# A change to a kernel

A Trainium2 kernel in raw Bass. Each change is traced through the code before it is run; then its result is given, and at the end why.

## The inputs

The reference program's inputs, by name, type and shape:

~~~text
x: float32 [4, 512, 512]
ctx_2048: float32 [4, 512, 512]
g_xattn: float32 [2]
g_ffn: float32 [2]
L0_xattn_w: float32 [512]
L0_xattn_u: float32 [512]
L0_ffn_w1: float32 [2048, 512]
L0_ffn_w2: float32 [2048, 512]
L0_ffn_w3: float32 [512, 2048]
L1_xattn_wq: float32 [512, 512]
L1_xattn_bq: float32 [512]
L1_xattn_wkv: float32 [1024, 512]
L1_xattn_bkv: float32 [1024]
L1_xattn_wp: float32 [512, 512]
L1_xattn_bp: float32 [512]
L1_ffn_gamma: float32 [512]
L1_ffn_W: float32 [512, 512]
~~~

## The kernel

This version passes the check below. Parts that the changes do not touch are left out, as marked.

~~~python
from contextlib import ExitStack
import concourse.bass as bass
from concourse import mybir
F32 = mybir.dt.float32
F16 = mybir.dt.float16
ALU = mybir.AluOpType
ACT = mybir.ActivationFunctionType
AX = mybir.AxisListType
P = 128
BATCH, SEQ, D = 4, 512, 512
TOK = BATCH * SEQ // P
TB = SEQ // P
DB = D // P
FF = 2048
FB = FF // P
FC = FF // 512
GS = 64
NG = 512 // GS
HEADS, DH = 16, 32
HG = P // DH
SCALE = DH ** -0.5
RND = 12582912.0
XUP = 1024.0
WUP = 256.0
LN_EPS = 1e-5
def up_to(eng, sem, value):
    if isinstance(value, int) and value <= 0:
        return
    eng.wait_ge(sem, value)
class Chain:
    def __init__(self, eng, sem):
        self.eng, self.sem, self.base, self.n = eng, sem, 0, 0
    def link(self, ins):
        ins.then_inc(self.sem, 1)
        self.n += 1
        self.eng.wait_ge(self.sem, self.base + self.n)
    def turn(self, per_turn, k):
        self.before, self.per_turn = self.base + self.n, per_turn
        self.base, self.n = self.before + per_turn * k, 0
    def turns_over(self, turns):
        assert self.n == self.per_turn, (self.n, self.per_turn)
        self.base, self.n = self.before + turns * self.per_turn, 0
def flamingo_kernel(nc, x, ctx_2048, g_xattn, g_ffn, w, u, w1, w2, w3, wq, bq, wkv, bkv, wp, bp, gamma, wl, out):
    stack = ExitStack()
    with stack:
        def sb(name, shape, dt):
            return stack.enter_context(nc.sbuf_tensor(name, shape, dt))
        def sem(name):
            return stack.enter_context(nc.semaphore(name))
# ... lines 50 to 58 left out
        X = sb("X", [P, TOK, D], F32)
        WQT = sb("WQT", [P, DB, D], F16)
        WPT = sb("WPT", [P, DB, D], F16)
        WLT = sb("WLT", [P, DB, D], F16)
        id32 = sb("id32", [P, P], F32)
        id16 = sb("id16", [P, P], F16)
        ones = sb("ones", [P, P], F32)
# ... lines 66 to 70 left out
        W_, U_, BQ, BK = vec[:, 0:4], vec[:, 4:8], vec[:, 8:12], vec[:, 12:16]
        TG = vec[:, 16:20]
        NWP, UP = vec[:, 20:24], vec[:, 24:28]
        DEC, US, UM = vec[:, 28:32], vec[:, 32:36], vec[:, 36:40]
        ABSM, SWQP, RWQP = vec[:, 40:48], vec[:, 48:56], vec[:, 56:64]
        vrows = sb("vrows", [4 * DB, P], F32)
        ffs = sb("ffs", [P, 16], F32)
        PART, MEAN = ffs[:, 0:4], ffs[:, 4:8]
# ... lines 79 to 87 left out
        A = sb("A", [P, 24576], F16)
# ... lines 89 to 95 left out
        NB = 51200
        B = sb("B", [P, NB], F16)
        used = [0]
        def part(count, dt, pat=None, **kw):
            n16 = count * (2 if dt == F32 else 1)
            a = B[:, used[0]:used[0] + n16]
            used[0] += n16
            assert used[0] <= NB, used[0]
            if dt == F32:
                a = a.bitcast(F32)
            return a.rearrange(pat, **kw) if pat else a
        WKVH = part(DB * 2 * D, F16, "p (k c) -> p k c", k=DB)
        WKVL = part(DB * 2 * D, F16, "p (k c) -> p k c", k=DB)
        CTX = part(TB * D, F32, "p (t d) -> p t d", t=TB)
        XN = part(TB * D, F32, "p (t d) -> p t d", t=TB)
        VT = part(DB * SEQ, F32, "p (k s) -> p k s", k=DB)
        CH = part(DB * SEQ, F16, "p (k s) -> p k s", k=DB)
        CL = part(DB * SEQ, F16, "p (k s) -> p k s", k=DB)
# ... lines 114 to 116 left out
        E = [T32[:, 0, :], T32[:, 1, :]]
        ER, FT, EV, SUMW, SUMV, IOTA, UE, UEV = (T32[:, n, :] for n in range(2, 10))
        YT = part(512, F32)
        JUNK = part(512, F32)
        KF = part(512, F32)
        KHL = [part(2 * 512, F16, "p (h s) -> p h s", h=2) for _ in range(2)]
        VO = [part(512, F32) for _ in range(2)]
# ... lines 124 to 128 left out
        PXN, PT, PD = part(512, F32), part(512, F32), part(512, F32)
        PHL = part(1024, F16, "p (h d) -> p h d", h=2)
        XQT = [part(1024, F16, "p (n t) -> p n t", t=P) for _ in range(2)]
# ... lines 132 to 136 left out
        HT = [part(1024, F16, "p (n t) -> p n t", t=P) for _ in range(FC)]
        gsm = part(64, F32, "p (n g) -> p n g", g=NG)
        KS = A[:, 0:8192].rearrange("p (h s) -> p h s", h=HEADS)
        QS = A[:, 8192:16384].rearrange("p (h s) -> p h s", h=HEADS)
        PR = [A[:, 16384 + 1024 * n:16384 + 1024 * (n + 1)].bitcast(F32) for n in range(8)]
        used[0] = 0
        VB = part(TB * D, F32, "p (t d) -> p t d", t=TB)
        NMX = part(16, F32, "p (t j) -> p t j", t=TB)
        NHL = part(32, F16, "p (t h j) -> p t h j", t=TB, h=2)
        CT = part(512, F16)
        OT, SM = part(512, F32), part(512, F32)
        RDEN = part(16, F32)
        sc3 = part(64, F32, "p (n t) -> p n t", t=TB)
        QM, QSC, QR = (sc3[:, n, :] for n in range(3))
        OM, OSC, OR, OST, FV, FR, ZM, ZAM, ZR, ZSC = (sc3[:, n, 0:2] for n in range(3, 13))
        at = used[0]
        QALL = part(BATCH * 2 * DB * SEQ, F16, "p (b h k s) -> p b h k s", b=BATCH, h=2, k=DB)
        over = used[0]
        LX = part(TB * D, F32, "p (t d) -> p t d", t=TB)
        LI = part(TB * D, F16, "p (t d) -> p t d", t=TB)
        LT = part(DB * SEQ, F16, "p (k s) -> p k s", k=DB)
        SXB = part(512, F32)
        DIAG = part(512, F32, "p (t r) -> p t r", t=TB)
        QF = [part(512, F32) for _ in range(2)]
        used[0] = over
        OALL = part(TOK * D, F32, "p (t d) -> p t d", t=TOK)
        used[0] = at
        OI = part(2 * D, F16, "p (t d) -> p t d", t=2)
        OIT = part(2 * D, F16, "p (n t) -> p n t", t=P)
        RO = part(2 * D, F32, "p (t d) -> p t d", t=2)
        Z = part(2 * D, F32, "p (t d) -> p t d", t=2)
        ZI = part(2 * D, F16, "p (t d) -> p t d", t=2)
        ZT = part(2 * D, F16, "p (n t) -> p n t", t=P)
        k_dram = nc.dram_tensor("k_parts", (BATCH, 2, D, SEQ), F16, kind="Internal").ap()
        v_dram = nc.dram_tensor("v_rows", (BATCH, SEQ, D), F32, kind="Internal").ap()
        bank = [stack.enter_context(nc.psum_tensor(f"bank{n}", [P, 512], F32)) for n in range(8)]
# ... lines 173 to 195 left out
        d_done, hi_done, lo_done, hT_ps, hT_out = sem("d_done"), sem("hi_done"), sem("lo_done"), sem("hT_ps"), sem("hT_out")
        down_ps, down_read, ff_done = sem("down_ps"), sem("down_read"), sem("ff_done")
        area_free = sem("area_free")
        st3, rstd3, qs3, rnd3, li3, diag3 = sem("st3"), sem("rstd3"), sem("qs3"), sem("rnd3"), sem("li3"), sem("diag3")
        lt_ps, lt_out, sx_ps, sx_out, qp_ps = sem("lt_ps"), sem("lt_out"), sem("sx_ps"), sem("sx_out"), sem("qp_ps")
        qf_ready, q_hi, q_lo = sem("qf_ready"), sem("q_hi"), sem("q_lo")
        kv_in, q_in = [sem(f"kv_in{g}") for g in range(DB)], [sem(f"q_in{g}") for g in range(DB)]
        ks_ones, row_ps, row_max, c_parts, c_ps, ct_ready, c_in = (
            sem("ks_ones"), sem("row_ps"), sem("row_max"), sem("c_parts"), sem("c_ps"), sem("ct_ready"), sem("c_in"))
        st_ps, exp_done, pv_tile, ot_ready, sm_ready = sem("st_ps"), sem("exp_done"), sem("pv_tile"), sem("ot_ready"), sem("sm_ready")
        o_ps, s_ps, den_ready, o_norm = sem("o_ps"), sem("s_ps"), sem("den_ready"), sem("o_norm")
        osc_ready, o_rounded, oi_ready, oi_ps, oit_out = sem("osc_ready"), sem("o_rounded"), sem("oi_ready"), sem("oi_ps"), sem("oit_out")
        w_ps, ro_ready, ro_bias, x3_ready, st4, f_ready = sem("w_ps"), sem("ro_ready"), sem("ro_bias"), sem("x3_ready"), sem("st4"), sem("f_ready")
        zs_ready, z_rounded, zi_ready, zi_ps, zt_out = sem("zs_ready"), sem("z_rounded"), sem("zi_ready"), sem("zi_ps"), sem("zt_out")
        z_ps, z_added = sem("z_ps"), sem("z_added")
        out_done = sem("out_done")
        NSMALL = 9
        T_GROUPS = ([(wkv_hi, WKVH, g) for g in range(4)] + [(wkv_lo, WKVL, g) for g in range(4)]
                    + [(ints[n].rearrange("p k d -> p (k d)"), t, g) for n, t in enumerate((WQT, WPT, WLT)) for g in range(2)])
# ... lines 215 to 217 left out
        UNITS = TOK // 2
        LAG = 3
        def pipeline(eng, step):
            for s in range(LAG):
                step(s, lambda u: 0 <= u < UNITS)
            with eng.Fori(LAG, UNITS) as s:
                step(s, lambda u: True)
            for s in range(UNITS, UNITS + LAG):
                step(s, lambda u: 0 <= u < UNITS)
        def batches(eng, turn_):
            turn_(0, True, False)
            with eng.Fori(1, BATCH - 1) as b:
                turn_(b, False, False)
            turn_(BATCH - 1, False, True)
        def following(b, g):
            return (b, g + 1) if g < DB - 1 else (b + 1, 0)
        def preceding(b, g):
            return (b, g - 1) if g else (b - 1, DB - 1)
        def scaled_count(x, n, more=0):
            return x * n + more
        block = stack.enter_context(nc.Block())
        @block.sync
        def _(sp):
# ... lines 241 to 254 left out
            def pieces(b, k):
                s = b * DB + k
                if isinstance(s, int):
                    up_to(sp, signs, s - 1)
                    up_to(sp, abs_done, s - 1)
                else:
                    sp.wait_ge(signs, s - 1)
                    sp.wait_ge(abs_done, s - 1)
                dst = wst[k % 2]
                for n, frm in enumerate((w1_rows[s], w2_rows[s], w3_rows[b][:, k * 512:k * 512 + 512])):
                    sp.dma_start(dst[:, n, :], frm).then_inc(piece_in[k % 2], 16)
            def stores(b, k):
                s = b * DB + k
                up_to(sp, key_hi, s + 1)
                up_to(sp, key_lo, s + 1)
                sp.dma_start(k_dram[b].rearrange("h (k p) s -> k p h s", p=P)[k], KHL[k % 2]).then_inc(k_out[k % 2], 16)
                up_to(sp, val_sb, s + 1)
                sp.dma_start(v_dram[b].rearrange("(t p) d -> t p d", p=P)[k], VO[k % 2]).then_inc(v_out[k % 2], 16)
            def mix(b, last):
                pieces(b, 0)
                pieces(b, 1)
                if not last:
                    sp.wait_ge(vT_ps, DB * b + DB)
                    sp.dma_start(CTX, ctx_rows[b + 1]).then_inc(ctx_in, 16)
                stores(b, 0)
                pieces(b, 2)
                stores(b, 1)
                pieces(b, 3)
                stores(b, 2)
                stores(b, 3)
# ... lines 285 to 291 left out
            sp.wait_ge(area_free, 1)
            def load_kv(b, g, first):
                if not first:
                    sp.wait_ge(pv_tile, ((b - 1) * DB + g + 1) * TB)
                for slot, part_ in ((0, 0), (1, 0), (2, 1)):
                    sp.dma_start(KS[DH * slot:DH * slot + DH, HG * g:HG * g + HG, :],
                                 k_dram[b][part_, g * P:g * P + P, :].rearrange("(j p) s -> p j s", p=DH)
                                 ).then_inc(kv_in[g], 16)
                sp.dma_start(VB[:, :, g * P:g * P + P],
                             v_dram[b].rearrange("(t p) d -> p t d", p=P)[:, :, g * P:g * P + P]).then_inc(kv_in[g], 16)
            def load_q(b, g):
                sp.wait_ge(q_hi, b * DB + g + 1)
                sp.wait_ge(q_lo, b * DB + g + 1)
                for slot, part_ in ((0, 0), (1, 1), (2, 0)):
                    for j in range(HG):
                        sp.dma_start(QS[DH * slot:DH * slot + DH, HG * g + j, :],
                                     QALL[DH * j:DH * j + DH, bass.ds(b, 1), part_, g, :].rearrange("p a s -> p (a s)")
                                     ).then_inc(q_in[g], 16)
            def send_c(b, g):
                sp.wait_ge(ct_ready, b * DB + g + 1)
                for h in range(2):
                    sp.dma_start(QS[96 + h:97 + h, HG * g:HG * g + HG, :], CT[HG * h:HG * h + HG, :]).then_inc(c_in, 16)
            for g in range(DB):
                load_kv(0, g, True)
            for g in range(DB):
                load_q(0, g)
            send_c(0, 0)
            def feed(b, first, last):
                for g in range(DB):
                    at_b, at_g = (b, DB - 1) if g == 0 else (b + 1, g - 1)
                    if not (first and g == 0 or last and g > 0):
                        load_kv(at_b, at_g, False)
                        load_q(at_b, at_g)
                    if not (last and g == DB - 1):
                        send_c(*following(b, g))
            batches(sp, feed)
            def store(s, live):
                if live(s - LAG):
                    u = s - LAG
                    sp.wait_ge(z_added, u + 1)
                    sp.dma_start(out_rows[:, bass.ds(u * 2, 2), :], X[:, bass.ds(u * 2, 2), :]).then_inc(out_done, 16)
# ... lines 333 to 335 left out
        def _(pool):
            step = Chain(pool, pool_step)
            for t in (id32, id16):
                step.link(nc.gpsimd.memset(t[:, :], 0.0))
                nc.gpsimd.affine_select(out=t[:, :], in_=t[:, :], compare_op=ALU.not_equal, fill=1.0, base=0,
                                        pattern=[[-1, P]], channel_multiplier=1).then_inc(consts_set, 1)
            nc.gpsimd.memset(ones[:, :], 1.0).then_inc(consts_set, 1)
            nc.gpsimd.memset(eps[:, 0:4], LN_EPS)
            nc.gpsimd.memset(eps[:, 4:8], 1e-6)
# ... lines 345 to 388 left out
            def prep(i):
                pool.wait_ge(st2, i + 1)
                step.link(nc.gpsimd.tensor_tensor(rs1[:, 0:1], mv1[:, 0, 1:2], eps[:, 0:1], ALU.add))
                nc.gpsimd.tensor_tensor(rs1[:, 0:1], rs1[:, 0:1], half[:, 0:1], ALU.pow).then_inc(rstd2, 1)
            def prep_lo(i):
                pool.wait_ge(xhl, i + 1)
                pool.wait_ge(xhi, i + 1)
                up_to(pool, xT_ps, i)
                nc.gpsimd.tensor_tensor(PHL[:, 1, :], PD, PHL[:, 0, :], ALU.subtract).then_inc(xlo, 1)
            def lo_part(c, q):
                pool.wait_ge(d_done, c + 1)
                pool.wait_ge(hi_done, c + 1)
                up_to(pool, hT_ps, c - 1)
                nc.gpsimd.tensor_tensor(HLb[q][:, 1, :], Db[q], HLb[q][:, 0, :], ALU.subtract).then_inc(lo_done, 1)
            prep(0)
            prep_lo(0)
            def tiles(k, last):
                for a in range(2):
                    i = 2 * k + a
                    more = not (last and a == 1)
                    for j in range(FC):
                        if more and j == 0:
                            prep(i + 1)
                        if more and j == 1:
                            prep_lo(i + 1)
                        lo_part(FC * i + j, j % 2)
# ... lines 415 to 420 left out
            pool.wait_ge(area_free, 1)
            nc.gpsimd.memset(KS[96:98, :, :], 1.0).then_inc(ks_ones, 1)
            pool.wait_ge(ks_ones, 1)
            def rstd(b):
                pool.wait_ge(st3, b + 1)
                step.link(nc.gpsimd.tensor_tensor(rs1[:, :], mv1[:, :, 1], eps[:, 0:TB], ALU.add))
                nc.gpsimd.tensor_tensor(rs1[:, :], rs1[:, :], half[:, 0:TB], ALU.pow).then_inc(rstd3, 1)
# ... lines 428 to 431 left out
            def out_step(s, live):
# ... lines 433 to 435 left out
                if live(s - 1):
# ... lines 437 to 442 left out
                    rows = X[:, bass.ds(u * 2, 2), :]
                    nc.gpsimd.tensor_tensor(rows, rows, RO, ALU.add).then_inc(x3_ready, 1)
            pipeline(pool, out_step)
        @block.scalar
        def _(act):
# ... lines 448 to 513 left out
            def prep_hi(i):
                act.wait_ge(xhl, i + 1)
                up_to(act, xT_ps, i)
                nc.scalar.copy(PHL[:, 0, :], PD).then_inc(xhi, 1)
            def prep_out(i, q):
                act.wait_ge(xT_ps, i + 1)
                up_to(act, b_ps, FC * (i - 1))
                nc.scalar.copy(XQT[q].rearrange("p n t -> p (n t)"), bank16[7]).then_inc(xT_out, 1)
            def silu(c, q):
                act.wait_ge(a_ps, c + 1)
                up_to(act, h_done, c - 1)
                nc.scalar.activation(SAb[q], bank[q][:, :], ACT.Silu, scale=SA).then_inc(silu_done, 1)
            def round_up(c, q):
                act.wait_ge(t_done, c + 1)
                nc.scalar.activation(Tb[q], Tb[q], ACT.Copy, bias=RND).then_inc(u_done, 1)
            def high(c, q):
                act.wait_ge(d_done, c + 1)
                up_to(act, hT_ps, c - 1)
                nc.scalar.copy(HLb[q][:, 0, :], Db[q]).then_inc(hi_done, 1)
            def turned_out(c, q):
                act.wait_ge(hT_ps, c + 1)
                up_to(act, down_ps, c - 3)
                nc.scalar.copy(HT[q].rearrange("p n t -> p (n t)"), bank16[4 + q % 2]).then_inc(hT_out, 1)
            prep_hi(0)
            prep_out(0, 0)
            def tiles(k, first, last):
                for a in range(2):
                    i = 2 * k + a
                    more = not (last and a == 1)
                    for j in range(FC):
                        c = FC * i + j
                        n = FC * a + j
                        silu(c, j % 2)
                        if not (first and n < 1):
                            high(c - 1, (j + 1) % 2)
                        round_up(c, j % 2)
                        if not (first and n < 2):
                            turned_out(c - 2, (j + 2) % FC)
                        if more and j == 1:
# ... lines 553 to 563 left out
            def rounding(b):
                act.wait_ge(qs3, b + 1)
                for t in range(TB):
                    last = nc.scalar.activation(LX[:, t, :], LX[:, t, :], ACT.Copy, bias=RND, scale=QR[:, t:t + 1])
                last.then_inc(rnd3, 1)
            def q_operands(b):
                for h in range(2):
                    act.wait_ge(lt_ps, b * 2 + h + 1)
                    if h == 0:
                        up_to(act, qp_ps, b * DB)
                    nc.scalar.copy(LT[:, 2 * h:2 * h + 2, :].rearrange("p k s -> p (k s)"), bank16[4 + h]).then_inc(lt_out, 1)
                act.wait_ge(sx_ps, b + 1)
                up_to(act, qf_ready, b * DB)
                nc.scalar.copy(SXB, bank[0][:, :]).then_inc(sx_out, 1)
            def high_q(b, k):
                act.wait_ge(qf_ready, b * DB + k + 1)
                nc.scalar.activation(QALL[:, bass.ds(b, 1), 0, k, :].rearrange("p a s -> p (a s)"), QF[k % 2], ACT.Identity,
                                     bias=BQ[:, k:k + 1]).then_inc(q_hi, 1)
            def make_q(b, first, last):
                high_q(b, 0)
                high_q(b, 1)
                if not last:
                    rounding(b + 1)
                high_q(b, 2)
                high_q(b, 3)
                if not last:
                    q_operands(b + 1)
            rounding(0)
            q_operands(0)
            batches(act, make_q)
            def c_out(b, g):
                n = b * DB + g
                act.wait_ge(c_ps, n + 1)
                up_to(act, c_in, n * 32)
                nc.scalar.copy(CT[0:8, :], bank16[4][0:8, 0:512]).then_inc(ct_ready, 1)
            def ot_out(b, g):
                n = b * DB + g
                act.wait_ge(pv_tile, n * TB + TB)
                up_to(act, o_ps, n)
                nc.scalar.copy(OT, bank[6][:, :]).then_inc(ot_ready, 1)
            def attend(b, first, last):
                for g in range(DB):
                    n = b * DB + g
                    for t in range(TB):
                        up_to(act, pv_tile, n * TB + t - 1)
                        for j in range(HG):
                            act.wait_ge(st_ps, n * 16 + HG * t + j + 1)
                            nc.scalar.activation(PR[(HG * t + j) % 8], bank[2 + j % 2][:, :], ACT.Exp,
                                                 scale=SCALE).then_inc(exp_done, 1)
                        if t == 0 and not (first and g == 0):
                            ot_out(*preceding(b, g))
                    if not (last and g == DB - 1):
                        c_out(*following(b, g))
            c_out(0, 0)
            batches(act, attend)
            ot_out(BATCH - 1, DB - 1)
            def out_step(s, live):
                if live(s):
                    act.wait_ge(osc_ready, s + 1)
                    for t in range(2):
                        row = OALL[:, bass.ds(s * 2 + t, 1), :].rearrange("p a d -> p (a d)")
                        last = nc.scalar.activation(row, row, ACT.Copy, bias=RND, scale=OR[:, t:t + 1])
# ... lines 626 to 641 left out
        def _(pe):
            mm, turn = nc.tensor.matmul, nc.tensor.transpose
            pe.wait_ge(consts_set, 4)
            pe.wait_ge(small_in, 16 * NSMALL)
            turn(bank[6][:, 0:4 * DB], vrows[:, :], id32[0:4 * DB, 0:4 * DB]).then_inc(vec_ps, 1)
            for g, (src, _, n) in enumerate(T_GROUPS):
                if g == 0:
# ... lines 649 to 653 left out
                if g >= 4:
                    pe.wait_ge(small_out_act if g % 2 == 0 else small_out_dve, (g - 4) // 2 + 1)
                if g == 12:
                    pass
                rows = src.rearrange("p (t k d) -> p t k d", k=DB, d=P)
                for t in range(2):
                    for k in range(DB):
                        last = turn(bank16[g % 4][:, (DB * t + k) * P:(DB * t + k + 1) * P], rows[:, 2 * n + t, k, :],
                                    id16[:, :])
                last.then_inc(small_turned, 1)
                if g == 7:
                    pe.wait_ge(wl_sum, 1)
                    pe.wait_ge(vec_dve, 1)
                    mm(bank[6][:, 0:1], ones[:, :], PART[:, 3:4], start=True, stop=True).then_inc(wl_mean_ps, 1)
            pe.wait_ge(swp_diag, 1)
            mm(bank[7][:, :], ones[:, :], T32[:, 2, :], start=True, stop=True).then_inc(swp_ps, 1)
            pe.wait_ge(small_out_act, 8)
            pe.wait_ge(small_out_dve, 7)
            def mix(b):
                def key_turn(k):
                    s = b * DB + k
                    pe.wait_ge(xn_ready, b + 1)
                    up_to(pe, exp_k, s)
                    for t in range(TB):
                        last = turn(bank[0][:, t * P:t * P + P], XN[:, t, k * P:k * P + P], id32[:, :])
                    last.then_inc(kT_ps, 1)
# ... lines 680 to 726 left out
            pe.wait_ge(means_in, 1)
            mm(bank[7][:, 0:3], ones[:, :], PART[:, 0:3], start=True, stop=True).then_inc(means_ps, 1)
            pe.wait_ge(ff_scales, 1)
            def x_turn(i):
                pe.wait_ge(xlo, i + 1)
                up_to(pe, xT_out, i)
                for h in range(2):
                    for k in range(DB):
                        last = turn(bank16[7][:, (DB * h + k) * P:(DB * h + k + 1) * P], PHL[:, h, k * P:k * P + P],
                                    id16[:, :])
                last.then_inc(xT_ps, 1)
# ... lines 738 to 750 left out
            def h_turn(c, q):
                pe.wait_ge(lo_done, c + 1)
                up_to(pe, hT_out, c - 1)
                for h in range(2):
                    for k in range(DB):
                        last = turn(bank16[4 + q][:, (DB * h + k) * P:(DB * h + k + 1) * P],
                                    HLb[q][:, h, k * P:k * P + P], id16[:, :])
                last.then_inc(hT_ps, 1)
            def down(i, j, c):
                pe.wait_ge(hT_out, c + 1)
                if j == 0:
                    up_to(pe, down_read, i)
                for m in range(2 * DB):
                    last = mm(bank[6][:, :], HT[j][:, m, :], W3T[:, DB * j + m % DB, :],
                              start=(j == 0 and m == 0), stop=(j == FC - 1 and m == 2 * DB - 1))
                last.then_inc(down_ps, 1)
            x_turn(0)
            def tiles(k, first, last):
                for a in range(2):
                    i = 2 * k + a
                    more = not (last and a == 1)
                    for j in range(FC):
# ... lines 773 to 776 left out
                        up(i, j, a, c)
                        if not (first and n < 2):
                            h_turn(c - 2, j % 2)
                        if not (first and a == 0):
                            down(i - 1, j, c - FC)
            tiles(0, True, False)
# ... lines 783 to 785 left out
            C = FC * TOK
# ... lines 787 to 793 left out
            Q_BANKS = (2, 3, 6, 7)
            def make_q(b, first, last):
                pe.wait_ge(li3, b + 1)
                for h in range(2):
                    up_to(pe, lt_out, (b - 1) * 2 + h + 1)
                    for kk in range(2):
                        for t in range(TB):
                            last_ = turn(bank16[4 + h][:, (TB * kk + t) * P:(TB * kk + t + 1) * P],
                                         LI[:, t, (2 * h + kk) * P:(2 * h + kk + 1) * P], id16[:, :])
                    last_.then_inc(lt_ps, 1)
                pe.wait_ge(diag3, b + 1)
                up_to(pe, sx_out, b)
                mm(bank[0][:, :], ones[:, :], DIAG.rearrange("p t r -> p (t r)"), start=True, stop=True).then_inc(sx_ps, 1)
                pe.wait_ge(lt_out, b * 2 + 2)
                for k in range(DB):
                    up_to(pe, qf_ready, (b - 1) * DB + k + 1)
                    for j in range(DB):
                        last_ = mm(bank[Q_BANKS[k]][:, :], WQT[:, j, k * P:k * P + P], LT[:, j, :],
                                   start=(j == 0), stop=(j == DB - 1))
                    last_.then_inc(qp_ps, 1)
            batches(pe, make_q)
            def rows(b, g, n):
                j, t = n // TB, n % TB
                if n == 0:
                    pe.wait_ge(kv_in[g], b * 64 + 64)
                    pe.wait_ge(q_in[g], b * 192 + 192)
                up_to(pe, row_max, (b * DB + g) * 16 + n - 1)
                mm(bank[n % 2][:, :], QS[0:96, HG * g + j, t * P:t * P + P], KS[0:96, HG * g + j, :],
                   start=True, stop=True).then_inc(row_ps, 1)
            def c_turn(b, g):
                n = b * DB + g
                pe.wait_ge(c_parts, n + 1)
                up_to(pe, den_ready, n - 1)
                for t in range(TB):
                    last_ = turn(bank16[4][0:8, t * P:t * P + P], NHL[:, t, :, :].rearrange("p h j -> p (h j)"), id16[:, :])
                last_.then_inc(c_ps, 1)
            def scores(b, g, t):
                n = b * DB + g
                if t == 0:
                    pe.wait_ge(c_in, n * 32 + 32)
                for j in range(HG):
                    up_to(pe, exp_done, n * 16 + HG * t + j - 1)
                    mm(bank[2 + j % 2][:, :], KS[0:98, HG * g + j, t * P:t * P + P], QS[0:98, HG * g + j, :],
                       start=True, stop=True).then_inc(st_ps, 1)
            def weigh(b, g, t):
                n = b * DB + g
                pe.wait_ge(exp_done, n * 16 + HG * (t + 1))
                if t == 0:
                    up_to(pe, ot_ready, n)
                    up_to(pe, sm_ready, n)
                for what in range(2):
                    for j in range(HG):
                        lhs = VB[:, t, (HG * g + j) * DH:(HG * g + j + 1) * DH] if what == 0 else ones[:, 0:DH]
                        last_ = mm(bank[6 + what][DH * j:DH * j + DH, :], lhs, PR[(HG * t + j) % 8],
                                   start=(t == 0), stop=(t == TB - 1))
                last_.then_inc(pv_tile, 1)
            def o_turn(b, g, final=False):
                n = b * DB + g
                pe.wait_ge(ot_ready, n + 1)
                up_to(pe, o_norm, n)
                for t in range(TB):
                    last_ = turn(bank[5][:, t * P:t * P + P], OT[:, t * P:t * P + P], id32[:, :])
                last_.then_inc(o_ps, 1)
                pe.wait_ge(sm_ready, n + 1)
                pe.wait_ge(ct_ready, n + (1 if final else 2))
                for t in range(TB):
                    last_ = mm(bank[4][:, HG * t:HG * t + HG], SM[:, t * P:t * P + P], id32[:, 0:P:DH], start=True, stop=True)
                last_.then_inc(s_ps, 1)
            ROWS_AT = ((0, 6), (6, 11), (11, 16), (16, 16))
            def attend(b, first, last):
                for g in range(DB):
                    opening, closing = first and g == 0, last and g == DB - 1
                    for t in range(TB):
                        if not closing:
                            for n in range(*ROWS_AT[t]):
                                rows(*following(b, g), n)
                        if t == 0 and not opening:
                            weigh(*preceding(b, g), TB - 1)
                        scores(b, g, t)
                        if t == 1 and not opening:
                            o_turn(*preceding(b, g))
                        if t == TB - 1 and not closing:
                            c_turn(*following(b, g))
                        if t:
                            weigh(b, g, t - 1)
            pe.wait_ge(sx_out, BATCH)
            pe.wait_ge(qf_ready, DB * BATCH)
            for n in range(16):
                rows(0, 0, n)
            c_turn(0, 0)
            batches(pe, attend)
            weigh(BATCH - 1, DB - 1, TB - 1)
            o_turn(BATCH - 1, DB - 1, True)
            pe.wait_ge(row_max, 16 * DB * BATCH)
            pe.wait_ge(exp_done, 16 * DB * BATCH)
            pe.wait_ge(den_ready, DB * BATCH)
            pe.wait_ge(o_norm, DB * BATCH)
            def turn_pair(to, src, done):
                for t in range(2):
                    for k in range(DB):
                        last_ = turn(to[:, (DB * t + k) * P:(DB * t + k + 1) * P], src[:, t, k * P:k * P + P], id16[:, :])
                last_.then_inc(done, 1)
            def project(first_bank, src, wt, done):
                for t in range(2):
                    for k in range(DB):
                        last_ = mm(bank[first_bank + t][:, :], src[:, DB * t + k, :], wt[:, k, :],
                                   start=(k == 0), stop=(k == DB - 1))
                last_.then_inc(done, 1)
# ... lines 902 to 921 left out
        def _(dve):
            step = Chain(dve, dve_step)
            link = step.link
            ts, tt, stt = nc.vector.tensor_scalar, nc.vector.tensor_tensor, nc.vector.scalar_tensor_tensor
            reduce, recip = nc.vector.tensor_reduce, nc.vector.reciprocal
            dve.wait_ge(small_in, 16 * NSMALL)
            dve.wait_ge(vec_ps, 1)
# ... lines 929 to 934 left out
            def stats(i):
                nc.vector.bn_stats(st[:, bass.ds(i, 1), :], X[:, bass.ds(i, 1), :])
# ... lines 937 to 946 left out
            def small_out(g):
                dve.wait_ge(small_turned, g + 1)
                nc.vector.tensor_copy(turned_rows(g), bank_rows(g)).then_inc(small_out_dve, 1)
# ... lines 950 to 989 left out
            def mix(b):
# ... lines 991 to 1002 left out
                def residual(s, k):
                    dve.wait_ge(yT_ps, s + 1)
                    rows = X[:, bass.ds(b * TB, TB), k * P:k * P + P]
                    stt(rows, bank[3][:, :].rearrange("p (t c) -> p t c", t=TB), TG[:, 0:1], rows,
                        ALU.mult, ALU.add).then_inc(mixed, 1)
                for k in range(DB):
# ... lines 1009 to 1022 left out
                    link(nc.vector.tensor_copy(UEV[:, 0:1], VT[:, k, 0:1]))
                    recip(UE, UE).then_inc(ratio_ready, 1)
                    if k > 0:
                        residual(s - 1, k - 1)
# ... lines 1027 to 1062 left out
            def prep_stats(i):
                nc.vector.memset(held[:, 3:4], 0.0)
                link(nc.vector.bn_stats(st1[:, 0, :], X[:, bass.ds(i, 1), :].rearrange("p a d -> p (a d)")))
                nc.vector.memset(held[:, 2:3], 0.0)
                nc.vector.bn_aggr(mv1[:, 0, :], st1[:, 0, :]).then_inc(st2, 1)
            def prep_quant(i):
                dve.wait_ge(rstd2, i + 1)
                link(ts(PXN, X[:, bass.ds(i, 1), :].rearrange("p a d -> p (a d)"), mv1[:, 0, 0:1], rs1[:, 0:1],
                        ALU.subtract, ALU.mult))
                link(reduce(gsm[:, 4, :], grouped(PXN), AX.X, ALU.max, apply_absolute_value=True))
                link(ts(gsm[:, 5, :], gsm[:, 4, :], 1.0 / 127.0, LN_EPS / 127.0, ALU.mult, ALU.max))
                link(recip(gsm[:, 6, :], gsm[:, 5, :]))
                ts(gsm[:, 7, :], gsm[:, 5, :], XUP, None, ALU.mult)
                link(tt(grouped(PT), grouped(PXN), spread(6), ALU.mult))
                link(ts(PT, PT, RND, RND, ALU.add, ALU.subtract))
                up_to(dve, xlo, i)
                tt(grouped(PD), grouped(PT), spread(7), ALU.mult).then_inc(xhl, 1)
            def hidden(c, q):
                dve.wait_ge(b_ps, c + 1)
                dve.wait_ge(silu_done, c + 1)
                stt(Hb[q], bank[2 + q][:, :], C2, SAb[q], ALU.mult, ALU.mult).then_inc(h_done, 1)
                dve.wait_ge(h_done, c + 1)
                link(reduce(gsm[:, 0, :], grouped(Hb[q]), AX.X, ALU.max, apply_absolute_value=True))
                link(ts(gsm[:, 1, :], gsm[:, 0, :], 1.0 / 127.0, EPSH, ALU.mult, ALU.max))
                link(recip(gsm[:, 2, :], gsm[:, 1, :]))
                tt(grouped(Tb[q]), grouped(Hb[q]), spread(2), ALU.mult).then_inc(t_done, 1)
            def scaled(c, q):
                dve.wait_ge(u_done, c + 1)
                up_to(dve, lo_done, c - 1)
                stt(grouped(Db[q]), grouped(Tb[q]), RND, spread(1), ALU.subtract, ALU.mult).then_inc(d_done, 1)
            def residual(i):
                if isinstance(i, int):
                    dve.wait_ge(down_ps, FC * (i + 1))
                else:
                    dve.wait_ge(down_ps, (i + 1) * FC)
                rows = X[:, bass.ds(i, 1), :].rearrange("p a d -> p (a d)")
                stt(rows, bank[6][:, :], C3, rows, ALU.mult, ALU.add).then_inc(down_read, 1)
            prep_stats(0)
            prep_quant(0)
            def tiles(k, first, last):
                for a in range(2):
                    i = 2 * k + a
# ... lines 1105 to 1124 left out
            C = FC * TOK
# ... lines 1126 to 1134 left out
            def q_stats(b):
                nc.vector.memset(held[:, 3:4], 0.0)
                for t in range(TB):
                    last_ = nc.vector.bn_stats(st1[:, t, :], flat(X[:, bass.ds(b * TB + t, 1), :]))
                link(last_)
                nc.vector.memset(held[:, 2:3], 0.0)
                for t in range(TB):
                    last_ = nc.vector.bn_aggr(mv1[:, t, :], st1[:, t, :])
                last_.then_inc(st3, 1)
            def q_norm(b):
# ... lines 1145 to 1150 left out
                link(ts(QSC, QM, 1.0 / 127.0, 1e-8, ALU.mult, ALU.max))
                recip(QR, QSC).then_inc(qs3, 1)
                up_to(dve, sx_ps, b)
                for t in range(TB):
                    last_ = ts(DIAG[:, t, :], id32[:, :], QSC[:, t:t + 1], None, ALU.mult)
                last_.then_inc(diag3, 1)
            def q_ints(b):
                dve.wait_ge(rnd3, b + 1)
                up_to(dve, lt_ps, b * 2)
                ts(LI, LX, RND, 127.0, ALU.subtract, ALU.min).then_inc(li3, 1)
            def q_full(b, k):
                dve.wait_ge(qp_ps, b * DB + k + 1)
                if k == 0:
                    dve.wait_ge(sx_out, b + 1)
                up_to(dve, q_hi, b * DB + k - 1)
                up_to(dve, q_lo, b * DB + k - 1)
                stt(QF[k % 2], bank[Q_BANKS[k]][:, :], SWQP[:, k:k + 1], SXB, ALU.mult, ALU.mult).then_inc(qf_ready, 1)
            def q_low(b, k):
                dve.wait_ge(qf_ready, b * DB + k + 1)
                dve.wait_ge(q_hi, b * DB + k + 1)
                rows = lambda h: flat(QALL[:, bass.ds(b, 1), h, k, :])
                stt(rows(1), QF[k % 2], BQ[:, k:k + 1], rows(0), ALU.add, ALU.subtract).then_inc(q_lo, 1)
            Q_BANKS = (2, 3, 6, 7)
            def make_q(b, first, last):
                if not last:
                    q_stats(b + 1)
                q_full(b, 0)
                q_full(b, 1)
                q_low(b, 0)
                if not last:
                    q_norm(b + 1)
                q_low(b, 1)
# ... lines 1183 to 1185 left out
                q_low(b, 3)
                if not last:
                    q_ints(b + 1)
            q_stats(0)
# ... lines 1190 to 1192 left out
            with dve.Fori(1, BATCH - 1) as b:
                step.turn(4, b - 1)
                make_q(b, False, False)
            step.turns_over(BATCH - 2)
            make_q(BATCH - 1, False, True)
            def maxima(b, g, n):
                r = (b * DB + g) * 16 + n
                j, t = n // TB, n % TB
                dve.wait_ge(row_ps, r + 1)
                reduce(NMX[:, t, j:j + 1], bank[n % 2][:, :], AX.X, ALU.max, negate=True).then_inc(row_max, 1)
            def max_parts(b, g):
                dve.wait_ge(row_max, (b * DB + g) * 16 + 16)
                up_to(dve, c_ps, b * DB + g)
                link(nc.vector.tensor_copy(NHL[:, :, 0, :], NMX))
                tt(NHL[:, :, 1, :], NMX, NHL[:, :, 0, :], ALU.subtract).then_inc(c_parts, 1)
            def sums_out(b, g):
                n = b * DB + g
                dve.wait_ge(pv_tile, n * TB + TB)
                up_to(dve, s_ps, n)
                nc.vector.tensor_copy(SM, bank[7][:, :]).then_inc(sm_ready, 1)
            def normalize(b, g):
                n = b * DB + g
                dve.wait_ge(s_ps, n + 1)
                recip(RDEN, bank[4][:, 0:16]).then_inc(den_ready, 1)
                dve.wait_ge(den_ready, n + 1)
                dve.wait_ge(o_ps, n + 1)
                tt(OALL[:, bass.ds(b * TB, TB), g * P:g * P + P].rearrange("p t (j e) -> p t j e", j=HG),
                   bank[5][:, :].rearrange("p (t j e) -> p t j e", t=TB, j=HG),
                   RDEN.rearrange("p (t j e) -> p t j e", t=TB, e=1).to_broadcast([P, TB, HG, DH]),
                   ALU.mult).then_inc(o_norm, 1)
            def attend(b, first, last):
                for g in range(DB):
                    opening, closing = first and g == 0, last and g == DB - 1
                    for n in range(16):
                        if not closing:
                            maxima(*following(b, g), n)
                        if n == 6 and not opening:
                            sums_out(*preceding(b, g))
                        if n == 13 and not opening:
                            normalize(*preceding(b, g))
                    if not closing:
                        max_parts(*following(b, g))
            for n in range(16):
                maxima(0, 0, n)
            max_parts(0, 0)
            attend(0, True, False)
            with dve.Fori(1, BATCH - 1) as b:
                step.turn(DB, b - 1)
                attend(b, False, False)
            step.turns_over(BATCH - 2)
# ... lines 1243 to 1248 left out
            def o_scales(u):
                nc.vector.memset(held[:, 3:4], 0.0)
                link(reduce(OM, pair(OALL, u), AX.X, ALU.max, apply_absolute_value=True))
                link(ts(OSC, OM, 1.0 / 127.0, 1e-8, ALU.mult, ALU.max))
                recip(OR, OSC).then_inc(osc_ready, 1)
                link(ts(OST, OSC, TG[:, 1:2], None, ALU.mult))
            def o_ints(u):
                dve.wait_ge(o_rounded, u + 1)
                up_to(dve, oi_ps, u)
                ts(OI, pair(OALL, u), RND, 127.0, ALU.subtract, ALU.min).then_inc(oi_ready, 1)
            def projected(u):
                dve.wait_ge(w_ps, u + 1)
                up_to(dve, x3_ready, u)
                for t in range(2):
                    last_ = stt(RO[:, t, :], bank[t][:, :], OST[:, t:t + 1], swp_all[:, :], ALU.mult, ALU.mult)
                last_.then_inc(ro_ready, 1)
            def z_stats(u):
                dve.wait_ge(x3_ready, u + 1)
                nc.vector.memset(held[:, 3:4], 0.0)
                for t in range(2):
                    last_ = nc.vector.bn_stats(st1[:, t, :], row(u, t))
                link(last_)
                nc.vector.memset(held[:, 2:3], 0.0)
                for t in range(2):
                    last_ = nc.vector.bn_aggr(mv1[:, t, :], st1[:, t, :])
                link(last_)
                ts(FV, mv1[:, 0:2, 1], 1.0 + 1e-6, 1e-6 * LN_EPS, ALU.mult, ALU.add).then_inc(st4, 1)
            def z_scales(u):
                dve.wait_ge(f_ready, u + 1)
                up_to(dve, zi_ready, u)
                for t in range(2):
                    last_ = stt(Z[:, t, :], row(u, t), mv1[:, t, 0:1], gam_all[:, :], ALU.subtract, ALU.mult)
                link(last_)
                link(reduce(ZM, Z, AX.X, ALU.max, apply_absolute_value=True))
                link(tt(ZAM, ZM, FR, ALU.mult))
                link(ts(ZAM, ZAM, 1e-5, None, ALU.add))
                link(recip(ZR, ZAM))
                stt(ZR, ZR, 127.0, FR, ALU.mult, ALU.mult).then_inc(zs_ready, 1)
            def z_ints(u):
                dve.wait_ge(z_rounded, u + 1)
                up_to(dve, zi_ps, u)
                ts(ZI, Z, RND, 127.0, ALU.subtract, ALU.min).then_inc(zi_ready, 1)
            def z_add(u):
                dve.wait_ge(z_ps, u + 1)
                for t in range(2):
                    last_ = stt(row(u, t), bank[2 + t][:, :], ZSC[:, t:t + 1], row(u, t), ALU.mult, ALU.add)
                last_.then_inc(z_added, 1)
# ... lines 1296 to 1321 left out
_INS = ['x', 'ctx_2048', 'g_xattn', 'g_ffn', 'L0_xattn_w', 'L0_xattn_u', 'L0_ffn_w1', 'L0_ffn_w2', 'L0_ffn_w3',
        'L1_xattn_wq', 'L1_xattn_bq', 'L1_xattn_wkv', 'L1_xattn_bkv', 'L1_xattn_wp', 'L1_xattn_bp', 'L1_ffn_gamma',
        'L1_ffn_W']
def kernel(**inputs):
# ... lines 1326 to 1331 left out
    for name in _INS:
        a = _np.ascontiguousarray(inputs[name])
        arrays[f"in_{name}_dram"] = a
        args.append(nc.dram_tensor(f"in_{name}_dram", a.shape, _mybir.dt.from_np(a.dtype), kind="ExternalInput").ap())
    out = nc.dram_tensor("out_0_dram", (BATCH, SEQ, D), F32, kind="ExternalOutput").ap()
# ... lines 1337 to 1340 left out
~~~

## The check

Each version is built for the chip and then run in the instruction-level simulator with its race detector on. The run must end, and the outputs must be finite and agree with the reference within bounds. A version can fail by a data race, a semaphore race, a deadlock, NaN or inf, wrong values, a read of memory that it has not written, or a refusal by the build. The simulator fills memory that was never written with NaN and refuses most reads of bytes that still belong to an earlier tile.

## Change 1, to the kernel above

~~~diff
--- before.py
+++ after.py
@@ -202,6 +202,7 @@
         kv_in, q_in = [sem(f"kv_in{g}") for g in range(DB)], [sem(f"q_in{g}") for g in range(DB)]
         ks_ones, row_ps, row_max, c_parts, c_ps, ct_ready, c_in = (
             sem("ks_ones"), sem("row_ps"), sem("row_max"), sem("c_parts"), sem("c_ps"), sem("ct_ready"), sem("c_in"))
+        pv_half = sem("pv_half")
         st_ps, exp_done, pv_tile, ot_ready, sm_ready = sem("st_ps"), sem("exp_done"), sem("pv_tile"), sem("ot_ready"), sem("sm_ready")
         o_ps, s_ps, den_ready, o_norm = sem("o_ps"), sem("s_ps"), sem("den_ready"), sem("o_norm")
         osc_ready, o_rounded, oi_ready, oi_ps, oit_out = sem("osc_ready"), sem("o_rounded"), sem("oi_ready"), sem("oi_ps"), sem("oit_out")
@@ -598,22 +599,22 @@
                 nc.scalar.copy(CT[0:8, :], bank16[4][0:8, 0:512]).then_inc(ct_ready, 1)
             def ot_out(b, g):
                 n = b * DB + g
-                act.wait_ge(pv_tile, n * TB + TB)
+                act.wait_ge(pv_half, n * TB + TB)
                 up_to(act, o_ps, n)
                 nc.scalar.copy(OT, bank[6][:, :]).then_inc(ot_ready, 1)
             def attend(b, first, last):
                 for g in range(DB):
                     n = b * DB + g
                     for t in range(TB):
+                        if t == 0 and not (first and g == 0):
+                            ot_out(*preceding(b, g))
                         up_to(act, pv_tile, n * TB + t - 1)
                         for j in range(HG):
+                            if t == TB - 1 and j == 2 and not (last and g == DB - 1):
+                                c_out(*following(b, g))
                             act.wait_ge(st_ps, n * 16 + HG * t + j + 1)
                             nc.scalar.activation(PR[(HG * t + j) % 8], bank[2 + j % 2][:, :], ACT.Exp,
                                                  scale=SCALE).then_inc(exp_done, 1)
-                        if t == 0 and not (first and g == 0):
-                            ot_out(*preceding(b, g))
-                    if not (last and g == DB - 1):
-                        c_out(*following(b, g))
             c_out(0, 0)
             batches(act, attend)
             ot_out(BATCH - 1, DB - 1)
@@ -827,26 +828,24 @@
                 for t in range(TB):
                     last_ = turn(bank16[4][0:8, t * P:t * P + P], NHL[:, t, :, :].rearrange("p h j -> p (h j)"), id16[:, :])
                 last_.then_inc(c_ps, 1)
-            def scores(b, g, t):
+            def scores(b, g, t, j):
                 n = b * DB + g
+                if t == 0 and j == 0:
+                    pe.wait_ge(c_in, n * 32 + 32)
+                up_to(pe, exp_done, n * 16 + HG * t + j - 1)
+                mm(bank[2 + j % 2][:, :], KS[0:98, HG * g + j, t * P:t * P + P], QS[0:98, HG * g + j, :],
+                   start=True, stop=True).then_inc(st_ps, 1)
+            def weigh(b, g, t, what):
+                n = b * DB + g
+                if what == 0:
+                    pe.wait_ge(exp_done, n * 16 + HG * (t + 1))
                 if t == 0:
-                    pe.wait_ge(c_in, n * 32 + 32)
+                    up_to(pe, (ot_ready, sm_ready)[what], n)
                 for j in range(HG):
-                    up_to(pe, exp_done, n * 16 + HG * t + j - 1)
-                    mm(bank[2 + j % 2][:, :], KS[0:98, HG * g + j, t * P:t * P + P], QS[0:98, HG * g + j, :],
-                       start=True, stop=True).then_inc(st_ps, 1)
-            def weigh(b, g, t):
-                n = b * DB + g
-                pe.wait_ge(exp_done, n * 16 + HG * (t + 1))
-                if t == 0:
-                    up_to(pe, ot_ready, n)
-                    up_to(pe, sm_ready, n)
-                for what in range(2):
-                    for j in range(HG):
-                        lhs = VB[:, t, (HG * g + j) * DH:(HG * g + j + 1) * DH] if what == 0 else ones[:, 0:DH]
-                        last_ = mm(bank[6 + what][DH * j:DH * j + DH, :], lhs, PR[(HG * t + j) % 8],
-                                   start=(t == 0), stop=(t == TB - 1))
-                last_.then_inc(pv_tile, 1)
+                    lhs = VB[:, t, (HG * g + j) * DH:(HG * g + j + 1) * DH] if what == 0 else ones[:, 0:DH]
+                    last_ = mm(bank[6 + what][DH * j:DH * j + DH, :], lhs, PR[(HG * t + j) % 8],
+                               start=(t == 0), stop=(t == TB - 1))
+                last_.then_inc((pv_half, pv_tile)[what], 1)
             def o_turn(b, g, final=False):
                 n = b * DB + g
                 pe.wait_ge(ot_ready, n + 1)
@@ -857,32 +856,40 @@
                 pe.wait_ge(sm_ready, n + 1)
                 pe.wait_ge(ct_ready, n + (1 if final else 2))
                 for t in range(TB):
-                    last_ = mm(bank[4][:, HG * t:HG * t + HG], SM[:, t * P:t * P + P], id32[:, 0:P:DH], start=True, stop=True)
+                    last_ = turn(bank[4][:, t * P:t * P + P], SM[:, t * P:t * P + P], id32[:, :])
                 last_.then_inc(s_ps, 1)
-            ROWS_AT = ((0, 6), (6, 11), (11, 16), (16, 16))
+            ORDER = ("r r v r w s r s r s r s",
+                     "r s r s v r s r s w r o",
+                     "r s r s v r s r s w r",
+                     "s s v c s s w")
             def attend(b, first, last):
                 for g in range(DB):
                     opening, closing = first and g == 0, last and g == DB - 1
+                    n = 0
                     for t in range(TB):
-                        if not closing:
-                            for n in range(*ROWS_AT[t]):
-                                rows(*following(b, g), n)
-                        if t == 0 and not opening:
-                            weigh(*preceding(b, g), TB - 1)
-                        scores(b, g, t)
-                        if t == 1 and not opening:
-                            o_turn(*preceding(b, g))
-                        if t == TB - 1 and not closing:
-                            c_turn(*following(b, g))
-                        if t:
-                            weigh(b, g, t - 1)
-            pe.wait_ge(sx_out, BATCH)
-            pe.wait_ge(qf_ready, DB * BATCH)
+                        j = 0
+                        for what in ORDER[t].split():
+                            if what == "r":
+                                if not closing:
+                                    rows(*following(b, g), n)
+                                n += 1
+                            elif what == "s":
+                                scores(b, g, t, j)
+                                j += 1
+                            elif what in "vw" and t:
+                                weigh(b, g, t - 1, "vw".index(what))
+                            elif what in "vw" and not opening:
+                                weigh(*preceding(b, g), TB - 1, "vw".index(what))
+                            elif what == "o" and not opening:
+                                o_turn(*preceding(b, g))
+                            elif what == "c" and not closing:
+                                c_turn(*following(b, g))
             for n in range(16):
                 rows(0, 0, n)
             c_turn(0, 0)
             batches(pe, attend)
-            weigh(BATCH - 1, DB - 1, TB - 1)
+            weigh(BATCH - 1, DB - 1, TB - 1, 0)
+            weigh(BATCH - 1, DB - 1, TB - 1, 1)
             o_turn(BATCH - 1, DB - 1, True)
             pe.wait_ge(row_max, 16 * DB * BATCH)
             pe.wait_ge(exp_done, 16 * DB * BATCH)
@@ -1213,7 +1220,7 @@
             def normalize(b, g):
                 n = b * DB + g
                 dve.wait_ge(s_ps, n + 1)
-                recip(RDEN, bank[4][:, 0:16]).then_inc(den_ready, 1)
+                recip(RDEN, bank[4][:, 0:512:DH]).then_inc(den_ready, 1)
                 dve.wait_ge(den_ready, n + 1)
                 dve.wait_ge(o_ps, n + 1)
                 tt(OALL[:, bass.ds(b * TB, TB), g * P:g * P + P].rearrange("p t (j e) -> p t j e", j=HG),
@@ -1226,7 +1233,7 @@
                     for n in range(16):
                         if not closing:
                             maxima(*following(b, g), n)
-                        if n == 6 and not opening:
+                        if n == 4 and not opening:
                             sums_out(*preceding(b, g))
                         if n == 13 and not opening:
                             normalize(*preceding(b, g))
~~~

### Trace

1. Hunks in order.
   - Sems: adds `pv_half`.
   - ACT: `ot_out` waits `pv_half` and moves ahead of the exps of t=0. `c_out` moves to t=3, before j=2. Touches banks 6 and 4, OT, CT.
   - PE: `scores` takes one j. `weigh` is split by `what` (bank 6 increments `pv_half`, bank 7 increments `pv_tile`).
   - PE: `o_turn` transposes SM into all 512 columns of bank 4.
   - PE: `ORDER` replaces `ROWS_AT`. `pe.wait_ge(sx_out, BATCH)` and `pe.wait_ge(qf_ready, DB * BATCH)` before `rows(0, 0, n)` are removed.
   - DVE: `recip` reads `bank[4][:, 0:512:DH]`. `sums_out` moves from n=6 to n=4.

2. `pv_half`. Each `weigh(..., 0)` increments it once, four per group. For group m, `ot_out` waits for 4m+4, which is the t=3 half. PE's next bank 6 write is `weigh(b, g, 0, 0)` of group m+1, with `up_to(pe, ot_ready, m+1)`. Bank 6 is ordered both ways. Bank 7 pairs with `pv_tile` and `sm_ready` likewise.

3. Does the split release PR or VB early? ACT waits for `pv_tile` n*4+t-1 before the exps of t. At t=2 that is n*4+1, the second half of t=0, issued after its first half. The Trainium skill says matmuls start and complete in program order, so both readers of those PR slots have finished. `load_kv` also waits for `pv_tile`, so VB is held as well. The second half omits `exp_done`, but v always precedes w in `ORDER` and waits for it.

4. `ORDER` counts. r: 6, 5, 5, 0, which is 16. s: 4 in each string. v and w: one each in all four. o once, c once. n reaches 15 and j reaches 3.

5. Can the new order deadlock? Take middle group n=5.
   - ACT begins with `ot_out(4)`: `pv_half` 20 and `o_ps` 4. PE's v at t=0 needs `exp_done` 80, already emitted, and `o_turn(3)` ran in group 4.
   - DVE's `sums_out` after maximum 4 needs `pv_tile` 20; w at t=0 follows row 2, and rows 3 and 4 come next without needing `sm_ready`. Row 6 needs `row_max` for maxima 0 to 4 only.
   - At t=1, w waits for `sm_ready` 5 after rows 6 to 9. DVE can provide it, since w at t=0 is past.
   - `o_turn(4)` waits for `ct_ready` 6, given by `c_out(5)` in the previous group. Normalize after maximum 13 uses it.
   - At t=3, PE issues two scores, v (needs `exp_done` 92, all of t=2), then `c_turn(6)`, which needs all sixteen maxima and `den_ready` 5. ACT does j=0 and j=1, then `c_out(6)`, then j=2. PE's score j=2 needs `exp_done` 93, already given by j=0. No cycle.
   - SP's `feed` waits for `pv_tile` of the preceding group, reached at t=0, and sends c before the next group's scores need `c_in`.
   - The last group skips r and c; the tail calls both halves and the final `o_turn`.

6. Widened bank 4. `turn(bank[4][:, t * P:t * P + P], SM..., id32)` is fp32 into an fp32 bank, and four 128-column outputs fill its 2 KiB. Column t*128+32j holds head j's sum, and the stride `0:512:DH` gives 16 values in (t, j) order, matching `RDEN`. `c_turn` uses the same bank as f16. `o_turn(m)` waits for `ct_ready` m+2, so ACT has read the parts. `c_turn(m+2)` waits for `den_ready` m+1, so DVE has read the sums. The final `o_turn(15)` waits for `o_norm` 15, which follows the reciprocal for group 14 on DVE. Values and order close.

7. The removed waits. Last trip of PE's `make_q`, b=3:
   - `mm(bank[0][:, :], ones..., DIAG...)` increments `sx_ps` to 4.
   - PE waits for `lt_out` 8.
   - Each k waits for `qf_ready` (b-1)*4+k+1, that is 9, 10, 11, 12.
   PE then enters `rows(0, 0, 0)`, which writes `bank[n % 2]`, bank 0, with `start=True`.

8. Who reads bank 0 at that time? ACT, in `q_operands(3)`: the two LT copies (`lt_out` 7 and 8), then `act.wait_ge(sx_ps, b + 1)`, `up_to(act, qf_ready, b * DB)` and `nc.scalar.copy(SXB, bank[0][:, :]).then_inc(sx_out, 1)`. This copy comes after both `lt_out` increments, so `lt_out` 8 does not cover it.

9. Could another wait of PE cover the copy?
   - `qf_ready` 13 would, since `q_full(3, 0)` on DVE waits for `sx_out` 4. PE waits only for 12, the last `q_full` of batch 2.
   - `up_to(pe, sx_out, b)` at b=3 covers only `sx_out` 3.
   - `rows` at n=0 waits for `kv_in[0]` 64 and `q_in[0]` 192. The first counts `load_kv(0, 0, True)`, which depends on no batch 3 work in the printed lines. The second counts the twelve DMAs of `load_q(0, 0)`, waiting for `q_hi` 1 and `q_lo` 1: batch 0.
   - `up_to(pe, row_max, -1)` returns at once, as it does for n=1.
   - Could `area_free`, whose increment is left out, come after the copy? The Pool waits for `area_free` 1 before its printed KS memset and only then defines `rstd`; `rstd3`, the increment of that stage, comes later on the same queue. Stage 3's scales therefore start after `area_free`, so it cannot depend on the end of batch 3.

10. Does the second removed wait matter separately? Banks 2, 3, 6 and 7 are next written by scores and weigh, behind `c_in` 32. That follows `c_turn(0, 0)`, which needs `c_parts` 1, issued on DVE after maxima that follow all of `make_q`. Those banks stay ordered. Row 2, the next write of bank 0, needs `row_max` 1, also behind `q_full(3, 0)` on DVE. Only row 0 is exposed.

11. Consequence for row 0. PE's sixteen projection matmuls stand between `lt_out` 8 and row 0, so the copy probably finishes earlier in time, and values may come out right. No semaphore says so. The Trainium skill states that engines run independently and that a TensorE write meeting a ScalarE read in one bank and quadrant is a collision, with wrong data for the reader. With the race detector on, these two accesses of bank 0 have no ordering edge.

12. Weighing. Interleaving, split semaphores and the full transpose of SM close. The missing `sx_out` 4 edge leaves bank 0's last SXB read unordered with the first row matmul, on every schedule as an ordering matter. A data race is forecast; wrong values would be a rarer result of the same fault.

Verdict before the run: it fails with a data race (chance of passing: 10 in 100).

### Result

The version failed with a data race.

~~~text
PsumBankConflict: PSUM bank conflict (core 0): Activation READ(bank0) and the earlier PE WRITE(bank0) both use PSUM bank 0, partitions 0-31, and nothing orders them: the earlier instruction is PE instruction #3193 and engine Activation is only synchronized with PE instructions through #3176.
Prior Instruction I-4789 :  PE Matmult wait:S[q_in0]>=192 out=[dt.float32@bank0_set:[[512, 128], [1, 512]]] in=[dt.float16@A_set:[[24576, 96], [1, 512]], dt.float16@A_set+8192:[[24576, 96], [1, 128]]] start_tensor_calc=True stop_tensor_calc=True tile_size=(128, 128) tile_position=(0, 0)  update:S[row_ps]++1
Current Instruction I-2193 : ACT TensorCopy wait:S[qf_ready]>=R[Activation_tmp_2183] out=[dt.float32@B_set+15728:[[25600, 128], [1, 512]]] in=[dt.float32@bank0_set:[[512, 128], [1, 512]]]  update:S[sx_out]++1
~~~

## Trying a fix

Steps 7 to 9 found this. PE #3193, waiting for `q_in0` 192, is `rows(0, 0, 0)`; I-2193 is the `SXB` copy of bank 0. #3176 is likely the `DIAG` matmul, the sixteen projections filling #3177 to #3192. Restoring the `sx_out` wait supplies the missing edge.

~~~diff
--- before.py
+++ after.py
@@ -885,4 +885,5 @@
                             elif what == "c" and not closing:
                                 c_turn(*following(b, g))
+            pe.wait_ge(sx_out, BATCH)
             for n in range(16):
                 rows(0, 0, n)
~~~

`sx_out` reaches 4 only when the last `SXB` copy is complete, so row 0 then follows that read of bank 0. ACT issues the copy after `sx_ps` 4 and `qf_ready` 12, neither of which needs row 0, so no cycle arises. `c_turn` waits for `c_parts`, which orders banks 2, 3, 6 and 7 without the removed `qf_ready` wait. A remaining risk is a fault in the new attention order that this conflict hid. Chance of passing: 90 in 100.

The patched version passed the check.

The run confirms that the restored wait cures the race and that no second fault lay behind it in the simulator; the patched version was not run on a chip. The split `weigh`, the new `ORDER` and the full transpose of SM stay. Given up is the freedom to start `rows(0, 0, 0)` while the last `SXB` copy reads. A wait for `qf_ready` 13 in the same place would also cover it, since `q_full(3, 0)` waits for `sx_out` 4.

## Why change 1 failed

Reuse of a PSUM bank by another engine, in the same quadrant, must be ordered after the last access there, here by a semaphore edge from its last reader, as the code, the Trainium skill and the message show. Before the change, `pe.wait_ge(sx_out, BATCH)` gave it, and so did the wait for `qf_ready` 16; the change removed both. A chip can be harmed. The skill's PSUM page says a TensorE write overlapping a ScalarE read raises a collision and corrupts the read; a write that lands first replaces the scales. No chip run shows it.

The trace in hindsight. The forecast was right. Steps 7 to 9 decided it and name the reported pair.

Step 11's guess, "the copy probably finishes earlier in time", is not borne out in the simulated run: the message lists the PE write as the earlier access, though it gives no times. The copy's own wait for `qf_ready` 3*4 = 12 would not hold it back, because `high_q(2, 3)` waits for the same value ahead of the LT copies on ACT, so `lt_out` 8 already implies it and all sixteen projections come after it.

Step 9's dismissal of `area_free` leaned on left-out lines: its increment and the part of `q_norm` that would use `rstd3`. The message settles that no such edge exists. The patched version's pass supports steps 2 to 6 in the simulator, since it keeps the split and the new order. It also supports step 10, since it leaves the `qf_ready` wait out.

To carry over. When a change deletes waits between two stages that reuse a PSUM bank, find the last access to that bank on each other engine and check that a remaining wait, directly or through a chain of waits, counts an increment that is ordered after that access completes, not an earlier one such as `lt_out`.
